# A change to a kernel

A Trainium2 kernel in raw Bass. Each change is traced through the code before it is run; then its result is given, and at the end why.

## The inputs

From the reference program:

~~~python
kernel_name = 'mk_conv_preact_d4_conv_nchw16_02b452'
~~~

The reference program's inputs, by name, type and shape:

~~~text
x: float32 [4, 16, 512, 512]
L0_conv_blk1_w1: float32 [1, 3, 5, 5]
L0_conv_blk1_b1: float32 [1]
L0_conv_blk1_w2: float32 [1, 3, 5, 5]
L0_conv_blk1_b2: float32 [1]
L0_conv_blk1_w3: float32 [1, 3, 5, 5]
L0_conv_blk1_b3: float32 [1]
L0_conv_blk1_a: float32 []
L0_conv_blk1_b: float32 []
L0_conv_blk1_c: float32 []
L0_conv_blk2_w1: float32 [1, 3, 5, 5]
L0_conv_blk2_b1: float32 [1]
L0_conv_blk2_w2: float32 [1, 3, 5, 5]
L0_conv_blk2_b2: float32 [1]
L0_conv_blk2_w3: float32 [1, 3, 5, 5]
L0_conv_blk2_b3: float32 [1]
L0_conv_blk2_a: float32 []
L0_conv_blk2_b: float32 []
L0_conv_blk2_c: float32 []
L1_conv_weight_int8: float32 [16, 16, 3, 3]
L1_conv_scale_weight: float32 [16]
L1_conv_bias: float32 [16]
L3_conv_w_real: float32 [16, 16, 3, 3]
L3_conv_w_imag: float32 [16, 16, 3, 3]
L3_conv_b_real: float32 [16]
L3_conv_b_imag: float32 [16]
~~~

## The kernel

This version passes the check below. Parts that the changes do not touch are left out, as marked.

~~~python
from contextlib import ExitStack
from dataclasses import dataclass
import numpy as np
import concourse.bass as bass
from concourse import mybir
F32 = mybir.dt.float32
F16 = mybir.dt.float16
ALU = mybir.AluOpType
ACT = mybir.ActivationFunctionType
AX = mybir.AxisListType
NB, NC, NH, NW = 4, 16, 512, 512
PAD = 8
PW = NW + 2 * PAD
RW = 2 * PW
CP = 32 * RW
VP = 2 * CP
# ... lines 17 to 25 left out
def constants():
# ... lines 27 to 57 left out
        r, ch = p // 16, p % 16
# ... lines 59 to 107 left out
    for c8 in range(8):
        hcs[:, c8, :, c8:24:8] = np.stack([np.ones((128, 4)), np.cos(th * h), np.sin(th * h)], 2)
        for m in range(3):
            for half in range(2):
                summed[8 * m + c8::32, half, 16 * m + 8 * half + c8] = 1
# ... lines 113 to 123 left out
        self.sem, self.n = sem, 0
# ... lines 125 to 135 left out
class Kernel:
    def __init__(self, nc, top, a, k, out):
        self.nc, self.top, self.a, self.k, self.out = nc, top, a, k, out
        self.x = a["x"]
        self.xs = nc.dram_tensor("xs", (NB, NC // 2 + 1, 16, 2, 32, RW), F16).ap()
        self.ys = nc.dram_tensor("ys", (NB, NC // 2 + 1, 16, 2, 32, RW), F16).ap()
# ... lines 142 to 168 left out
    def sem(self, name):
        return self.top.enter_context(self.nc.semaphore(name))
# ... lines 171 to 173 left out
        self.sem = sem
# ... lines 175 to 202 left out
    v.wait_ge(s_pe, base + 1)
    ch.step(v, v.tensor_scalar(K.mean[:, 0:n], psum[:, 0:n], 1.0 / 128, None, ALU.mult))
    ch.step(v, v.tensor_tensor(d, mv[:, :, 0], K.mean[:, 0:n], ALU.subtract))
    ch.step(v, v.tensor_tensor(d, d, d, ALU.mult))
    marks.append(ch.step(v, v.tensor_tensor(d, d, mv[:, :, 1], ALU.add)))
    v.wait_ge(s_pe, base + 2)
    ch.step(v, v.tensor_scalar(K.f_t[1][:, 0:n], psum[:, 0:n], 1.0 / 128, None, ALU.mult))
    return marks
def spread_p(p, ch_sem, marks, K, mv, psum, n, s_pe):
    p.wait_ge(ch_sem, marks[0])
    p.matmul(psum[:, 0:n], K.ones[:, :], mv[:, :, 0], start=True, stop=True).then_inc(s_pe, 1)
    p.wait_ge(ch_sem, marks[1])
    p.matmul(psum[:, 0:n], K.ones[:, :], K.f_t[0][:, 0:n], start=True, stop=True).then_inc(s_pe, 1)
def own(v, ch, K, dst, tab, tmp):
    mine = K.pt[:, 8:16]
    each = bass.AP(tensor=mine.tensor, offset=mine.offset, ap=[list(mine.ap[0]), [0, NB], [1, 8]])
    tv = tmp[:, 0:32].rearrange("p (b g) -> p b g", g=8)
    ch.step(v, v.tensor_tensor(tv, tab[:, 0:32].rearrange("p (b g) -> p b g", g=8), each, ALU.mult))
    ch.step(v, v.tensor_reduce(dst, tv, AX.X, ALU.add))
def layer0(K):
    nc, a, k, top = K.nc, K.a, K.k, K.top
    sb, ps, sem = K.sb, K.ps, K.sem
    xs, ys, x, x1 = K.xs, K.ys, K.x, K.x1
    f_t, rstd, ones, pt = K.f_t, K.rstd, K.ones, K.pt
    cscale, cbias, wq, swq, gm, vm, sv, blhs = K.cscale, K.cbias, K.wq, K.swq, K.gm, K.vm, K.sv, K.blhs
    NU = NB * 16
    NG = 8 * NB
    with ExitStack() as ctx:
        xin = [sb(ctx, f"a_x{i}", [128, 2, 2048], F32) for i in range(2)]
        h = sb(ctx, "a_hl", [128, 8, 2, PW], F16)
        wc = [sb(ctx, f"wc{i}", [128, 2, 2, 3, 9, 32], F16) for i in range(2)]
        ast = sb(ctx, "a_st", [128, 8, 6], F32)
        am = sb(ctx, "a_mv", [128, 1, 2], F32)
        amm = sb(ctx, "a_mr", [128, 2], F32)
        ap = ps(ctx, "a_p", [128, 512])
        rep = sb(ctx, "rep", [16, 128], F32)
        w16 = sb(ctx, "w16", [16, 3, 144], F32)
        rp = sb(ctx, "rp", [128, 3, 144], F32)
        qf = sb(ctx, "qf", [128, 3, 128], F32)
        ur = sb(ctx, "ur", [128, 6, 16, 3], F32)
        ui = sb(ctx, "ui", [128, 6, 16, 3], F32)
        vf = sb(ctx, "vf", [48, 6, 48], F32)
        c2b = sb(ctx, "c2b", [128, 16], F32)
        tfb = sb(ctx, "tfb", [128, 288], F32)
        tt_ = [sb(ctx, f"c_t{i}", [128, 512], F32) for i in range(3)]
        chs = sb(ctx, "w_chs", [128, 2, 2, 64], F32)
        mw = [sb(ctx, f"w_mw{i}", [128, 2, n], F32) for i, n in enumerate((48, 80))]
        mwh = [sb(ctx, f"w_mwh{i}", [128, 2, n], F16) for i, n in enumerate((48, 80))]
        wt = [sb(ctx, f"w_wt{i}", [128, 1792], F16) for i in range(2)]
        yt = [sb(ctx, f"c_y{i}", [128, 4, 2, PW], F16) for i in range(2)]
        st = sb(ctx, "c_st", [128, 8, 6], F32)
        win = [sb(ctx, "c_w0", [128, 16, RW], F16)]
        with ExitStack() as inner:
            sel = sb(inner, "sel", [96, 3, 32, 128], F16)
            emb = sb(inner, "emb", [15, 3, 96], F32)
            tri = sb(inner, "tri", [96, 3], F32)
            wd = sb(inner, "wd", [15, 2, 3, 5], F32)
            we = sb(inner, "we", [15, 2, 3, 9], F32)
            pv = sb(inner, "pv", [128, 2, 8], F32)
            cc = sb(inner, "cc", [96, 2, 9], F32)
            cp = sb(inner, "cp", [96, 3, 2, 9], F16)
            cch = sb(inner, "cch", [96, 18], F16)
            c2 = sb(inner, "c2", [128, 32], F32)
            s0 = sb(inner, "s0", [128, 2, 2], F32)
            p1 = ps(inner, "p1", [128, 512])
            p3 = ps(inner, "p3", [128, 3, 2, 512])
        win.append(sb(ctx, "c_w1", [128, 16, RW], F16))
        pp = ps(ctx, "c_p", [128, 4, 512])
        pq = ap[:, 16:512]
# ... lines 272 to 279 stand in the diff
        c_pe, c_act, c_hi, c_lo, c_pad, c_bn, c_mm, c_ag = (sem("c_" + n) for n in ("pe", "act", "hi", "lo", "pad", "bn", "mm", "ag"))
        w_c, w_f, w_t, w_sel, w_hi = (sem("w_" + n) for n in ("c", "f", "t", "sel", "hi"))
        w_td = [sem(f"w_td{i}") for i in range(2)]
        ch = Chain(a_v)
        mark = {}
        def place(u):
# ... lines 286 to 294 stand in the diff
        def pair(b, g, slot=0, bk=0):
            return ((b * 9 + g) * 16 * 2 + slot) * CP + bk * RW
        def n_xs(i):
            return 16 * sum(2 + (r % 8 in (0, 7)) for r in range(i))
# ... lines 299 to 305 stand in the diff
            return xin[u % 2][:, 0, :].rearrange("p (g w) -> p g w", w=NW)
        def views(i):
            xr = xin[i % 2][:, :, :].rearrange("p c (r w) -> p c r w", w=NW)
            if i == 1:
                return [(xr[:, c], yt[c][:, :, 0, PAD:PAD + NW], yt[c][:, :, 1, PAD:PAD + NW]) for c in range(2)]
            return [(xr, *(h[:, :, l, PAD:PAD + NW].rearrange("p (c r) w -> p c r w", c=2) for l in range(2)))]
        def halves_of(i):
            return yt if i == 1 else [h[:, 4 * c:4 * c + 4] for c in range(2)]
        def wide(blk, z, var):
            if z is None:
                return p3[:, var, :, 0:288].rearrange("p h (c b d) -> p b d h c", b=2, d=9)[:, blk]
            return wc[0][:, blk, z, var].rearrange("p d (h c) -> p d h c", h=2)
        pads = [(slice(0, PAD), slice(2 * PAD, PAD, -1)), (slice(PAD + NW, PW), slice(PW - PAD - 2, PW - 2 * PAD - 2, -1))]
        d0 = f_t[0][:, 0:1]
        ve, sq, r0, t0 = (z[:, 0:1] for z in f_t[2:6])
        with nc.Block() as block:
            @block.vector
            def _(v):
                def v0(i):
                    v.wait_ge(a_ld[i % 2], 128 * (i // 2 + 1))
                    for j in range(8):
                        v.bn_stats(ast[:, j, :], xin[i % 2][:, j // 4, 512 * (j % 4):512 * (j % 4) + 512]).then_inc(a_bn, 1)
                    v.wait_ge(a_bn, 8 * (i + 1))
                    mark["m", i] = ch.step(v, v.bn_aggr(am[:, 0, :], ast[:, :, :].rearrange("p a b -> p (a b)")))
                def v1(i):
                    v.wait_ge(a_p, 2 * i + 1)
                    ch.step(v, v.tensor_scalar(amm[:, 0:1], ap[:, 0:1], 1.0 / 128, None, ALU.mult))
                    ch.step(v, v.tensor_tensor(d0, am[:, :, 0], amm[:, 0:1], ALU.subtract))
                    mark["d", i] = ch.step(v, v.scalar_tensor_tensor(d0, d0, d0, am[:, :, 1], ALU.mult, ALU.add))
                def v2(i):
                    v.wait_ge(a_p, 2 * i + 2)
                    ch.step(v, v.tensor_scalar(f_t[1][:, 0:1], ap[:, 1:2], 1.0 / 128, None, ALU.mult))
                    mark["rt", i] = root(v, ch, a_rt, i + 1, ve, sq, r0, t0, f_t[1][:, 0:1], rstd[:, 0:1], EPS5)
                    ch.step(v, v.tensor_scalar(amm[:, 1:2], rstd[:, 0:1], GS, None, ALU.mult))
                    xv = xin[i % 2][:, :, :].rearrange("p c n -> p (c n)")
                    v.tensor_scalar(xv, xv, amm[:, 0:1], amm[:, 1:2], ALU.subtract, ALU.mult).then_inc(a_g, 1)
                    v.wait_ge(a_g, i + 1)
                def v3(i):
                    v.wait_ge(a_hi, i + 1)
                    for xr, hi, lo in views(i):
                        t = v.tensor_tensor(lo, xr, hi, ALU.subtract)
                    t.then_inc(a_lo, 1)
                def taps():
                    v.wait_ge(w_ld, 320)
                    for d, runs in enumerate([[(2, 0, 5)], [(1, 0, 2), (4, 2, 1), (6, 3, 2)], [(0, 0, 2), (4, 2, 1), (7, 3, 2)]]):
                        for to, fr, n in runs:
                            mark["we"] = ch.step(v, v.tensor_tensor(
                                we[:, :, d, to:to + n], wd[:, :, d, fr:fr + n], over(pv[0:15, :, d:d + 1], [[8, 2], [0, n]]), ALU.mult))
                def square():
                    v.wait_ge(w_p, 1)
                    ch.step(v, v.tensor_copy(cc[:, :, :].rearrange("p b d -> p (b d)"), p1[0:96, 0:18]))
                    sq_ = c2[0:27, 8:26].rearrange("p (b d) -> p b d", b=2)
                    ch.step(v, v.tensor_tensor(sq_, cc[0:27], cc[0:27], ALU.mult))
                    mark["sum"] = ch.step(v, v.tensor_reduce(c2[0:27, 0:2], sq_, AX.X, ALU.add))
                def pieces():
                    v.wait_ge(w_p, 2)
                    mark["w"] = ch.step(v, v.tensor_scalar(c2[:, 2:4], p1[:, 32:34], 1e-30, None, ALU.max))
                    v.wait_ge(w_rt, 1)
                    ch.step(v, v.reciprocal(c2[:, 6:8], c2[:, 4:6]))
                    ch.step(v, v.tensor_scalar(s0[:, 0, :], c2[:, 6:8], WS, None, ALU.mult))
                    ch.step(v, v.tensor_tensor(cc[:, :, :], cc[:, :, :], over(s0[0:96, 0, :], [[1, 2], [0, 9]]), ALU.mult))
                    for z in range(3):
                        ch.step(v, v.tensor_copy(cp[:, z], cc[:, :, :]))
                        if z < 2:
                            ch.step(v, v.tensor_tensor(cc[:, :, :], cc[:, :, :], cp[:, z], ALU.subtract))
                    c18 = cch[:, :].rearrange("p (b d) -> p b d", b=2)
                    ch.step(v, v.tensor_scalar(c18, cp[:, 0], tri[:, 0:1], None, ALU.mult))
                    for z in (1, 2):
                        mark["cch"] = ch.step(v, v.scalar_tensor_tensor(c18, cp[:, z], tri[:, z:z + 1], c18, ALU.mult, ALU.add))
# ... lines 375 to 450 left out
                    ts(ui[q, 5], rr[q, 0], m0, ALU.mult, -1.0, ALU.mult)
                    for t in range(3):
                        six(ur[q, 3 + t], ui[q, 3 + t], [vf[:, f, 16 * t:16 * t + 16] for f in range(6)])
                    ts(vf[:, :, :], vf[:, :, :], sv[q, 0:1])
                    ch.step(v, v.tensor_copy(vm[:, 0], vf[:, :, :]))
                    tt(vm[:, 1], vf[:, :, :], vm[:, 0], ALU.subtract)
                    ts(blhs[:, :], blhs[:, :], sv[0:2, 0:1], ALU.mult, GS, ALU.mult)
                    ts(sv[:, 1:2], sv[:, 1:2], 1.0 / GS)
                    v.wait_ge(w_c, 16)
                def table(ht, z):
                    w0 = 8 * ht + 4 * z
                    src = [gm[:, t, :].rearrange("p (f a o) -> p f a o", a=2, o=16)[:, :, 0] if z == 0 else
                           gm[:, t, 16:96].rearrange("p (f o) -> p f o", o=16) for t in range(3)]
                    m0, m1 = (mw[z][:, r].rearrange("p (f o) -> p f o", o=16) for r in range(2))
                    v.scalar_tensor_tensor(m0, src[1], chs[:, z, 0, ht:ht + 1], src[0], ALU.mult, ALU.add).then_inc(w_f, 1)
                    v.wait_ge(w_f, w0 + 1)
                    v.scalar_tensor_tensor(m1, src[2], chs[:, z, 1, ht:ht + 1], m0, ALU.mult, ALU.add).then_inc(w_f, 1)
                    v.wait_ge(w_f, w0 + 2)
                    if ht:
                        v.wait_ge(w_t, 6 * (ht - 1) + 2 + 4 * z)
                    v.tensor_copy(mwh[z][:, 0], mw[z][:, 1]).then_inc(w_f, 1)
                    v.wait_ge(w_f, w0 + 3)
                    v.tensor_tensor(mwh[z][:, 1], mw[z][:, 1], mwh[z][:, 0], ALU.subtract).then_inc(w_f, 1)
                def halves(u, g):
                    n = 4 * u + g
                    y, tl = yt[u % 2], tt_[n % 3]
                    hi, lo = y[:, g, 0, PAD:PAD + NW], y[:, g, 1, PAD:PAD + NW]
                    v.wait_ge(c_act, n + 1)
                    if u >= 2 and g == 0:
                        v.wait_ge(c_yd[u % 2], n_ys(u))
                    elif g == 0:
                        v.wait_ge(a_sd, n_xs(2))
                    v.tensor_scalar(hi, tl[:, :], YS, None, ALU.mult).then_inc(c_hi, 1)
                    v.wait_ge(c_hi, n + 1)
                    v.scalar_tensor_tensor(lo, tl[:, :], YS, hi, ALU.mult, ALU.subtract).then_inc(c_lo, 1)
                def total(u, g):
                    blk, b, p, half = place(u)
                    n, xw, tl = 4 * u + g, xwin(u), tt_[(4 * u + g) % 3]
                    v.wait_ge(c_act, n + 1)
                    if g == 0:
                        v.wait_ge(c_xd[u % 2], 32 * ((u - NU) // 2 + 1))
                    v.tensor_tensor(xw[:, g, :], tl[:, :], xw[:, g, :], ALU.add).then_inc(c_lo, 1)
                    v.wait_ge(c_lo, n + 1)
                    if g == 0 and half == 0 and u > NU:
                        v.wait_ge(c_ag, (u - NU) // 2)
                    v.bn_stats(st[:, 4 * half + g, :], xw[:, g, :]).then_inc(c_bn, 1)
                def extremes(u, g):
                    c = 4 * (u - NU) + g
                    v.tensor_reduce(K.x1max[:, c:c + 1], xwin(u)[:, g, :], AX.X, ALU.max).then_inc(c_mm, 1)
                    v.tensor_reduce(K.x1min[:, c:c + 1], xwin(u)[:, g, :], AX.X, ALU.min).then_inc(c_mm, 1)
                def gather(u):
                    blk, b, p, half = place(u)
                    r = u - NU
                    if half == 1:
                        v.wait_ge(c_bn, 4 * (r + 1))
                        v.bn_aggr(K.mv1[:, r // 2, :], st[:, :, :].rearrange("p a b -> p (a b)")).then_inc(c_ag, 1)
                ch.step(v, v.memset(ones[:, :], 1.0))
                ch.step(v, v.memset(we[:, :, :, :], 0.0))
                mark["blhs"] = ch.step(v, v.memset(blhs[:, :], 0.0))
                v0(0), v1(0), v2(0)
                v0(1), v1(1)
                v3(0)
                v2(1)
                taps()
                square()
                v3(1)
                pieces()
                norms()
                v0(2), v1(2)
# ... lines 520 to 526 stand in the diff
                            channel_weights()
                        if (u, g) == (4, 3):
                            scaled_weights()
                        if (u, g) in ((2, 2), (3, 1)):
                            mark["v", u] = ch.n
                        if table_of(u) is not None and g % 2 == 0:
                            table(table_of(u), g // 2)
                        (total if blk else halves)(u, g)
                        if blk:
                            extremes(u, g)
                    if blk:
                        gather(u)
            @block.tensor
            def _(p):
                def p0(i):
                    p.wait_ge(a_v, mark["m", i])
                    p.matmul(ap[:, 0:1], ones[:, :], am[:, :, 0], start=True, stop=True).then_inc(a_p, 1)
                def p1_(i):
                    p.wait_ge(a_v, mark["d", i])
                    p.matmul(ap[:, 1:2], ones[:, :], d0, start=True, stop=True).then_inc(a_p, 1)
                def products(u, g):
# ... lines 548 to 557 stand in the diff
                        p.wait_ge(c_act, n - 3)
                    for di, dx in enumerate(DX):
                        for z, (wl, xl) in enumerate(((0, 0), (0, 1), (1, 0))):
                            for j in range(4):
                                bk = 4 * g + j
                                var = 0 if (half, bk) == (0, 0) else (2 if (half, bk) == (1, 15) else 1)
                                t = p.matmul(
# ... lines 565 to 570 stand in the diff
                p0(1)
                p1_(1)
                p.wait_ge(w_ld, 320)
                p.wait_ge(a_v, mark["we"])
                for d in range(3):
                    t = p.matmul(p1[0:96, 0:18], emb[:, d, :], we[:, :, d, :], start=d == 0, stop=d == 2)
                t.then_inc(w_p, 1)
                p.wait_ge(a_v, mark["sum"])
                p.matmul(p1[:, 32:34], ones[0:27, :], c2[0:27, 0:2], start=True, stop=True).then_inc(w_p, 1)
                p.wait_ge(w_sel, 16)
                p.wait_ge(a_v, mark["cch"])
                for var in range(3):
                    for col in range(32):
                        t = p.matmul(p3[:, var, col // 16, 18 * (col % 16):18 * (col % 16) + 18], sel[:, var, col, :],
                                     cch[:, :], start=True, stop=True)
                t.then_inc(w_p, 1)
                p0(2)
                p1_(2)
# ... lines 589 to 600 stand in the diff
                            p.matmul(pq[:, 0:432], rep[:, :], w16[:, :, :].rearrange("p j n -> p (j n)"), start=True, stop=True).then_inc(w13_p, 1)
                        if (u, g) == (3, 1):
                            p.wait_ge(a_v, mark["g3"])
                            p.wait_ge(a_v, mark["v", 3])
                            p.matmul(pq[:, 0:1], ones[:, :], c2b[:, 0:1], start=True, stop=True).then_inc(w13_p, 1)
            @block.scalar
            def _(s):
                def hi(i):
                    s.wait_ge(a_g, i + 1)
                    if i > 1:
                        s.wait_ge(a_sd, n_xs(i))
                    for xr, hi_, lo_ in views(i):
                        t = s.activation(hi_, xr, ACT.Copy)
                    t.then_inc(a_hi, 1)
                def evict(u, g):
                    blk, b, _, half = place(u)
                    n = 4 * u + g
                    s.wait_ge(c_pe, n + 1)
                    if n >= 3:
                        s.wait_ge(c_lo, n - 2)
                    s.activation(tt_[n % 3][:, :], pp[:, n % 4, :], ACT.Tanh,
                                 bias=cbias[:, blk:blk + 1], scale=cscale[:, blk:blk + 1]).then_inc(c_act, 1)
                for blk in range(2):
                    pre = f"L0_conv_blk{blk + 1}_"
                    for d, nm in enumerate("abc"):
                        s.dma_start(wd[:, blk, d, :], a[f"{pre}w{d + 1}"].rearrange("a k y x -> (a k y) x")).then_inc(w_ld, 16)
                        s.dma_start(pv[:, blk, d:d + 1], dram(a[pre + nm], 0, [[0, 128], [1, 1]])).then_inc(w_ld, 16)
                        s.dma_start(pv[:, blk, 3 + d:4 + d], dram(a[f"{pre}b{d + 1}"], 0, [[0, 128], [1, 1]])).then_inc(w_ld, 16)
                s.dma_start(emb[:, :, :], k["emb"]).then_inc(w_ld, 16)
                s.dma_start(tri[:, :], k["tri"]).then_inc(w_ld, 16)
                s.dma_start(sel[:, :, :, :], k["sel"]).then_inc(w_sel, 16)
                root_step(s, a_v, mark["rt", 0], a_rt, ve, sq)
                hi(0)
                root_step(s, a_v, mark["rt", 1], a_rt, ve, sq)
                hi(1)
                root_step(s, a_v, mark["w"], w_rt, c2[:, 2:4], c2[:, 4:6])
                s.wait_ge(w_p, 3)
                for blk in range(2):
                    for var in range(3):
                        s.activation(wide(blk, 0, var), wide(blk, None, var), ACT.Copy).then_inc(w_hi, 1)
# ... lines 641 to 647 stand in the diff
                            root_step(s, a_v, mark["sv"], w13_rt, c2b[:, 1:2], c2b[:, 2:3])
                        evict(u, g)
                        if st_ == 2:
                            hi(i)
            @block.gpsimd
            def _(q):
                def mirror(i):
                    q.wait_ge(a_lo, i + 1)
                    for t in yt if i == 1 else [h]:
                        hv = t[:, :, :, :].rearrange("p r l w -> p (r l) w")
                        for to, fr in pads:
                            t = q.tensor_copy(hv[:, :, to], hv[:, :, fr])
                    t.then_inc(a_pad, 1)
                def table(ht, z):
                    wx = wt[ht % 2][:, 384 * z:384 * z + 384].rearrange("p (l f r o) -> p l f r o", l=2, f=3, o=16)
                    mt = wt[ht % 2][:, 768:1792].rearrange("p (l f r o) -> p l f r o", l=2, f=4, o=16)
                    q.wait_ge(w_f, 8 * ht + 4 * z + 4)
                    if ht >= 2 and z == 0:
                        q.wait_ge(w_td[ht % 2], 16 * (ht // 2))
                    for l in range(2):
                        row = over(pt[:, 28:32], [[0, 3], [1, 4], [0, 16]])
                        if z == 0:
                            q.tensor_tensor(wx[:, l], over(mwh[0][:, l, :], [[16, 3], [0, 4], [1, 16]]), row, ALU.mult).then_inc(w_t, 1)
                            continue
                        q.tensor_tensor(wx[:, l], over(mwh[1][:, l, :], [[32, 3], [0, 4], [1, 16]]), row, ALU.mult).then_inc(w_t, 1)
                        q.tensor_tensor(mt[:, l], over(mwh[1][:, l, 16:80], [[16, 4], [0, 8], [1, 16]]),
                                        over(pt[:, 32:40], [[0, 4], [1, 8], [0, 16]]), ALU.mult).then_inc(w_t, 1)
                mirror(0)
# ... lines 676 to 682 stand in the diff
                            table(table_of(u), g // 2)
                        if u < NU:
                            hv = yt[u % 2][:, g]
                            q.wait_ge(c_lo, 4 * u + g + 1)
                            for to, fr in pads:
                                q.tensor_copy(hv[:, :, to], hv[:, :, fr]).then_inc(c_pad, 1)
            @block.sync
            def _(e):
                def load_x(i, channels=(0, 1)):
                    b, g = divmod(i, 8)
                    if i >= 2:
                        e.wait_ge(a_lo, i - 1)
                    for c, r in ((c, r) for c in channels for r in range(4)):
                        e.dma_start(xin[i % 2][:, c, NW * r:NW * r + NW],
                                    dram(x, ((b * NC + 2 * g + c) * NH + 16 * r) * NW, [[NW, 16], [64 * NW, 8], [1, NW]])).then_inc(a_ld[i % 2], 16)
                def store_xs(i):
                    b, g = divmod(i, 8)
                    e.wait_ge(a_pad, i + 1)
                    for c, gp, slot in [(0, g, 1), (1, g + 1, 0)] + [(1, 0, 0)] * (g == 0) + [(0, 8, 1)] * (g == 7):
                        e.dma_start(dram(xs, pair(b, gp, slot), [[VP, 16], [4 * RW, 8], [1, 4 * RW]]),
                                    halves_of(i)[c][:, :, :, :].rearrange("p r l w -> p (r l w)")).then_inc(a_sd, 16)
                def load(u, g):
                    blk, b, p, half = place(u)
                    src = ys if blk else xs
                    if u >= 2:
                        e.wait_ge(c_pe, 4 * (u - 2) + g + 1)
                    elif u == 1 and g == 0:
                        e.wait_ge(a_v, mark["wc"])
                    if blk:
                        r = 16 * b + 2 * min(7, p + 1) + 2
                        e.wait_ge(c_yd[0], n_ys(r))
                        e.wait_ge(c_yd[1], n_ys(r + 1))
                    else:
                        e.wait_ge(a_sd, n_xs(8 * b + min(7, p + 1) + 1))
                    for gp in (0, 1) if p == 0 else (p + 1,):
# ... lines 718 to 724 stand in the diff
                        e.wait_ge(c_mm, 8 * (r - 1))
                        e.wait_ge(c_1d[u % 2], 128 * (r // 2))
                    else:
                        e.wait_ge(a_lo, NG - 1 + u % 2)
                    for m in range(2):
                        e.dma_start(xwin(u)[m::2], rows(x, u, m, NW, NH * NW)).then_inc(c_xd[u % 2], 16)
                def store_y(u, g):
                    blk, b, p, half = place(u)
                    e.wait_ge(c_pad, 8 * u + 2 * g + 2)
                    y = yt[u % 2][:, g].rearrange("p l w -> p (l w)")
                    for m, gp, slot in [(0, p, 1), (1, p + 1, 0)] + [(1, 0, 0)] * (p == 0) + [(0, 8, 1)] * (p == 7):
                        e.dma_start(dram(ys, pair(b, gp, slot, 16 * half) + g * 4 * RW, [[RW, 4], [VP, 16], [1, RW]]), y[m::2]).then_inc(c_yd[u % 2], 16)
                def store_x1(u, g):
                    e.wait_ge(c_lo, 4 * u + g + 1)
                    blk, b, p, half = place(u)
                    for m in range(2):
                        e.dma_start(dram(x1[b], (2 * p + m) * 4 * NW + (2 * half + g // 2) * NW + g % 2 * 64 * 4 * NC * NW,
                                         [[4 * NC * NW, 64], [1, NW]]), xwin(u)[m::2, g]).then_inc(c_1d[u % 2], 16)
                def store_table(ht):
                    e.wait_ge(w_t, 6 * (ht + 1))
                    e.dma_start(K.wtab[ht], wt[ht % 2][:, :]).then_inc(w_td[ht % 2], 16)
                load_x(0)
                load_x(1)
                e.dma_start(rep[:, :], k["rep"]).then_inc(w13_ld, 16)
                e.dma_start(pt[:, :], k["pt"]).then_inc(w13_ld, 16)
                e.dma_start(w16[:, 0, :].rearrange("i (o t) -> i o t", o=16), a["L1_conv_weight_int8"].rearrange("o i y x -> i o (y x)")).then_inc(w13_ld, 16)
                for j, nm in ((1, "L3_conv_w_real"), (2, "L3_conv_w_imag")):
                    e.dma_start(w16[:, j, :], a[nm].rearrange("i o y x -> i (o y x)")).then_inc(w13_ld, 16)
                for nm, j in (("L1_conv_scale_weight", 0), ("L1_conv_bias", 1)):
                    e.dma_start(swq[:, j:j + 1], dram(a[nm], 0, [[0, 8], [1, 16], [1, 1]])).then_inc(w13_ld, 16)
                e.dma_start(K.bf[:, :], dram(a["L1_conv_bias"], 0, [[0, 128], [1, 16]])).then_inc(w13_ld, 16)
                e.dma_start(chs[:, :, :, :], k["chs"]).then_inc(w_c, 16)
                e.wait_ge(a_v, mark["blhs"])
                for j, nm in enumerate(("L3_conv_b_real", "L3_conv_b_imag")):
                    e.dma_start(blhs[j:j + 1, 0:16], a[nm].rearrange("(p n) -> p n", p=1)).then_inc(w13_ld, 16)
                store_xs(0)
                load_x(2)
                store_xs(1)
                for u in range(2):
                    for g in range(4):
                        load(u, g)
                load_x(3)
                for q in range(2):
                    e.dma_start(wc[1][q:128:2].rearrange("p a b v d c -> p (a b v d c)"),
# ... lines 769 to 777 stand in the diff
                            load(u + 2, g)
                        if u + 2 < 2 * NU and late and g == 3:
                            for gg in range(4):
                                load(u + 2, gg)
                        if blk:
# ... lines 783 to 792 stand in the diff
                    e.wait_ge(c_1d[q], 128 * (NU // 2))
                    e.wait_ge(w_td[q], 16 * 32)
def layer1(K, F):
    nc, k = K.nc, K.k
    sb, ps, sem = K.sb, K.ps, K.sem
    f_t, rstd, mean, ones, pt = K.f_t, K.rstd, K.mean, K.ones, K.pt
    swq, wq, whq, xin, d_io = K.swq, K.wq, K.whq, F.ring, F.io
    NXD, NQ, NR, AHEAD = len(F.ring), 6, 3, 7
    NI = NB * 16
    NT = 4 * NI
    with ExitStack() as ctx:
        id32 = sb(ctx, "d_id", [128, 128], F32)
        mx = sb(ctx, "d_mx", [128, 2, 32], F32)
        mxt = sb(ctx, "d_mxt", [64, 1], F32)
        mxd = sb(ctx, "d_mxd", [64, 64], F32)
        sm = sb(ctx, "d_sm", [128, 40], F32)
        qm = sb(ctx, "d_qm", [128, 4], F32)
        qr = sb(ctx, "d_qr", [128, 4], F32)
        qb = sb(ctx, "d_qb", [128, 4], F32)
        up = sb(ctx, "d_up", [128, 1], F32)
        down = sb(ctx, "d_down", [128, 1], F32)
        pp = ps(ctx, "d_pp", [128, 8, 512])
        p1, p2 = pp[:, 0, :], pp[:, 1, :]
        tq = [sb(ctx, f"d_t{i}", [128, 4, NW], F32) for i in range(NR)]
        qt = [sb(ctx, f"d_q{i}", [128, 4, NW + 2], F16) for i in range(NQ)]
        hq = [sb(ctx, f"d_h{i}", [128, 2, NW + 2], F16) for i in range(3)]
        sx = sb(ctx, "d_sx", [128, 4, NW], F32)
        sq_ = sb(ctx, "d_sq", [128, 4, NW + 2], F16)
        qs = sb(ctx, "d_qs", [128, 2, 4], F32)
        qv = sb(ctx, "d_qv", [128, 2], F32)
        st = [sb(ctx, f"d_st{i}", [128, 64, 6], F32) for i in range(2)]
        mv = sb(ctx, "d_mv", [128, NB, 2], F32)
        d_hd = [sem(f"d_hd{i}") for i in range(3)]
        d_sl, d_z, d_c, d_m = (sem("d_" + n) for n in ("sl", "z", "c", "m"))
        d_id, d_v, d_p, d_rt, d_n, d_r, d_q, d_h, d_pe, d_x, d_bn, d_ag = (
            sem("d_" + n) for n in ("idl", "v", "p", "rt", "n", "r", "q", "h", "pe", "x", "bn", "ag"))
        ch = Chain(d_v)
        mark = {}
        with nc.Block() as block:
            @block.vector
            def _(v):
                def close(n):
                    i, j = divmod(n, 4)
                    xj = xin[i % NXD][:, j, :]
                    if i < 2:
                        v.wait_ge(d_h, i + 1)
                    else:
                        v.wait_ge(d_pe, n + 1)
                    v.scalar_tensor_tensor(xj, pp[:, 4 * (i % 2) + j, :], sm[:, 3:4], xj, ALU.mult, ALU.add).then_inc(d_x, 1)
                def clip(i):
                    q = qt[i % NQ][:, :, :].rearrange("p a w -> p (a w)")
                    v.wait_ge(d_c, i + 1)
                    v.tensor_scalar(q, q, 127.0, -127.0, ALU.min, ALU.max).then_inc(d_q, 1)
                def measure(n):
                    i, j = divmod(n, 4)
                    b, g = divmod(i, 16)
                    s = st[b % 2]
                    v.wait_ge(d_x, n + 1)
                    if (g, j) == (0, 0) and b >= 2:
                        v.wait_ge(d_ag, b - 1)
                    v.bn_stats(s[:, 4 * g + j, :], xin[i % NXD][:, j, :]).then_inc(d_bn, 1)
                    if (g, j) == (15, 3):
                        v.wait_ge(d_bn, n + 1)
                        v.bn_aggr(mv[:, b, :], s[:, :, :].rearrange("p a b -> p (a b)")).then_inc(d_ag, 1)
                for t_, (tab, op, sg) in enumerate(((K.x1max, ALU.max, 1.0), (K.x1min, ALU.min, -1.0))):
                    tv = tab[:, :].rearrange("p (u h) -> p u h", h=8)
                    ch.step(v, v.tensor_reduce(mx[:, t_, :], tv, AX.X, op))
                    mark["mx"] = ch.step(v, v.tensor_scalar(mx[:, t_, :], mx[:, t_, :], sg, None, ALU.mult))
# ... lines 861 to 960 left out
            def _(s):
                def scale_in(i):
                    b, g = divmod(i, 16)
# ... lines 964 to 1001 left out
            def _(e):
                def item(t, i):
                    b, g = divmod(i, 16)
# ... lines 1005 to 1025 left out
                def halo(i):
                    b, g = divmod(i, 16)
# ... lines 1028 to 1039 left out
                    for z in range(2):
                        for t in range(2):
                            for s_, src in enumerate((above, below)):
                                p0 = 64 * z + 32 * t + 16 * s_
                                e.dma_start(hq[i % 3][p0:p0 + 16].rearrange("p a w -> p (a w)")[:, 0:2 * (NW + 2) - t],
# ... lines 1045 to 1055 left out
                for i in range(NI + 2):
# ... lines 1057 to 1062 left out
                    elif i < NI:
# ... lines 1064 to 1066 left out
def layer2(K, F):
    nc, k = K.nc, K.k
    sb, ps, sem = K.sb, K.ps, K.sem
# ... lines 1070 to 1075 left out
    with ExitStack() as ctx:
# ... lines 1077 to 1093 left out
        ch = Chain(e_v)
        mark = {}
        def cols(j):
            return max(0, 128 * j - 8), min(512, 128 * j + 136)
        with nc.Block() as block:
            @block.vector
            def _(v):
# ... lines 1101 to 1137 left out
                mark["sum"] = spread_v(v, ch, K, mv3, pv[:, 0, :], 64, e_p, 0)
# ... lines 1139 to 1151 left out
            def _(p):
                def first(i):
                    h = hl[i % 3]
                    for wb in range(4):
# ... lines 1156 to 1160 left out
                        elif i:
# ... lines 1162 to 1193 left out
                def fourth(b):
                    p.wait_ge(e_mo, 2 * b + 2)
                    for half in range(2):
                        t = p.matmul(pm[0:48, :], summed[:, half, :], mo[half][:, :], start=half == 0, stop=half == 1)
# ... lines 1198 to 1210 left out
                spread_p(p, e_v, mark["sum"], K, mv3, pv[:, 0, :], 64, e_p)
            @block.scalar
            def _(s):
                def prepare(i):
                    b, c = divmod(i, NC)
# ... lines 1216 to 1276 left out
            def _(e):
                def plane(t, i):
                    b, c = divmod(i, NC)
# ... lines 1280 to 1286 left out
                def store(i):
                    b, c = divmod(i, NC)
# ... lines 1289 to 1301 left out
def layer3(K, F):
    nc, k, out = K.nc, K.k, K.out
    sb, ps, sem = K.sb, K.ps, K.sem
# ... lines 1305 to 1310 left out
    with ExitStack() as ctx:
# ... lines 1312 to 1339 left out
        ch = Chain(f_v)
        mark = {}
# ... lines 1342 to 1345 left out
        def place(i):
            s_, b = divmod(i, NB)
            return hl[s_ % 3][:, :, b], qh[s_ % 3][:, :, b]
# ... lines 1349 to 1351 left out
        def wait_done(e, i):
            if 0 <= i < NB:
                e.wait_ge(f_os, 3 * (i + 1))
            elif i >= NB:
                e.wait_ge(f_o, i - NB + 1)
        with nc.Block() as block:
            @block.vector
            def _(v):
                def low(i):
                    n, h = item(i)[2], place(i)[0]
                    v.wait_ge(f_hi, i + 1)
                    v.tensor_tensor(h[0:n, 1, :, 0:256], par(gt[i % 3][0:n, :]), h[0:n, 0, :, 0:256], ALU.subtract).then_inc(f_lo, 1)
                def q_low(i):
                    n, qq = item(i)[2], place(i)[1]
# ... lines 1366 to 1422 left out
            def _(p):
                def turn(i):
                    n, h = item(i)[2], place(i)[0]
# ... lines 1426 to 1460 left out
                def product(i, bank, fx):
                    n = item(i)[2]
                    h, qq = place(i)
# ... lines 1464 to 1468 left out
                def half(i, f, bank, l, wl, of_q, start, stop):
                    ht = i // NB - 1
                    w, r = (wq[ht % 3], place(i)[1]) if of_q else (wx[ht % 3], place(i)[0])
# ... lines 1472 to 1484 left out
                def round1(i):
# ... lines 1486 to 1491 left out
                    for z, (l, wl) in enumerate(passes):
                        half(i, 0, 0, l, wl, False, False, False)
                        t = half(i, 1, 1, l, wl, True, z == 0, False)
                    t.then_inc(f_r, 1)
                def round2(i):
# ... lines 1497 to 1502 left out
                    for z, (l, wl) in enumerate(passes):
                        half(i, 1, 1, l, wl, False, False, z == 2)
                        t = half(i, 0, 0, l, wl, True, False, z == 2)
                    t.then_inc(f_p01, 1)
                def round3(i):
# ... lines 1508 to 1514 left out
                    for z, (l, wl) in enumerate(passes):
                        if i < NI:
                            x_ = half(i, 2, 2 + i % 2, l, wl, False, z == 0, False)
                            if z == 2:
                                x_.then_inc(f_r, 1)
                        if i > NB:
                            q_ = half(i - 1, 2, 2 + (i - 1) % 2, l, wl, True, False, z == 2)
# ... lines 1522 to 1542 left out
            def _(s):
# ... lines 1544 to 1552 left out
                def high(i):
                    n, h = item(i)[2], place(i)[0]
# ... lines 1555 to 1569 left out
                def hilbert(i):
                    n, qq = item(i)[2], place(i)[1]
# ... lines 1572 to 1716 left out
~~~

## The check

Each version is built for the chip and then run in the instruction-level simulator with its race detector on. The run must end, and the outputs must be finite and agree with the reference within bounds. A version can fail by a data race, a semaphore race, a deadlock, NaN or inf, wrong values, a read of memory that it has not written, or a refusal by the build. The simulator fills memory that was never written with NaN and refuses most reads of bytes that still belong to an earlier tile.

## Change 1, to the kernel above

~~~diff
--- before.py
+++ after.py
@@ -272,8 +272,7 @@
         w_ld, w_p, w_rt, w13_ld, w13_p, w13_rt, a_v = (sem(n) for n in ("w0_ld", "w0_p", "w0_rt", "w13_ld", "w13_p", "w13_rt", "a_v"))
         a_ld = [sem(f"a_ld{i}") for i in range(2)]
         a_sd, a_bn, a_p, a_rt, a_g, a_hi, a_lo, a_pad, w_sw = (sem("a_" + n) for n in ("sd", "bn", "p", "rt", "g", "hi", "lo", "pad", "sw"))
-        c_ld = [sem(f"c_ld{i}") for i in range(2)]
-        c_l0 = [sem(f"c_l0{i}") for i in range(2)]
+        c_ld = [[sem(f"c_ld{i}{j}") for j in range(4)] for i in range(2)]
         c_yd = [sem(f"c_yd{i}") for i in range(2)]
         c_xd = [sem(f"c_xd{i}") for i in range(2)]
         c_1d = [sem(f"c_1d{i}") for i in range(2)]
@@ -286,9 +285,13 @@
             blk, r = divmod(u, NU)
             b, q = divmod(r, 16)
             return blk, b, q // 2, q % 2
-        def stage_of(u, g):
-            nxt, half = (u + 1) // 2 + 2, u % 2
-            return (nxt, (g + 2) % 4) if nxt < NG and g // 2 == half else (None, None)
+        def first_group(i):
+            image, j = divmod(i - 3, 8)
+            return 64 * image + 4 + 7 * j if i > 2 else -2
+        steps = {first_group(i) + z: (i, z) for i in range(2, NG) for z in range(4) if first_group(i) + z >= 0}
+        loads_x = {first_group(i - 2) + 4 + 2 * c: (i, c) for i in range(4, NG) for c in range(2)}
+        def stage_of(n):
+            return steps.get(n, (None, None))
         def rows(t, u, m, row, chan):
             blk, b, p, half = place(u)
             return dram(t, b * NC * NH * NW + (2 * p + m) * chan + 256 * half * row, [[row, 64], [64 * row, 4], [1, NW]])
@@ -299,7 +302,7 @@
         def n_ys(u):
             return 16 * sum(8 + 4 * (place(r)[2] in (0, 7)) for r in range(u % 2, u, 2))
         def n_win(u):
-            return 128 * sum(1 + (place(r)[2] == 0) for r in range(u % 2, u + 1, 2) if r)
+            return 32 * sum(1 + (place(r)[2] == 0) for r in range(u % 2, u + 1, 2))
         def table_of(u):
             return u - 60 if 0 <= u - 60 < 64 else None
         def xwin(u):
@@ -520,7 +523,7 @@
                 for u in range(2 * NU):
                     blk, b, p, half = place(u)
                     for g in range(4):
-                        i, s = stage_of(u, g)
+                        i, s = stage_of(4 * u + g)
                         if i is not None:
                             (v0, v1, v2, v3)[s](i)
                         if (u, g) == (2, 3):
@@ -548,10 +551,7 @@
                     blk, b, pr, half = place(u)
                     n = 4 * u + g
                     pg, buf, wu = pp[:, n % 4, :], win[half], wc[pr % 2]
-                    if u == 0:
-                        p.wait_ge(c_l0[g // 2], 128)
-                    elif g == 0:
-                        p.wait_ge(c_ld[half], n_win(u))
+                    p.wait_ge(c_ld[half][g], n_win(u))
                     if (u, g) == (2, 0):
                         p.wait_ge(w_sw, 32)
                     if n >= 4:
@@ -565,6 +565,12 @@
                                     pg[32 * j:32 * j + 32, :], wu[:, blk, wl, var, di, :],
                                     buf[:, bk, xl * PW + PAD + dx:xl * PW + PAD + dx + NW],
                                     start=(di == 0 and z == 0), stop=(di == 8 and z == 2), tile_position=(0, 32 * j))
+                        if di == 4:
+                            i, s = stage_of(n - 1)
+                            if s == 0:
+                                p0(i)
+                            if s == 1:
+                                p1_(i)
                     t.then_inc(c_pe, 1)
                 p0(0)
                 p1_(0)
@@ -589,12 +595,7 @@
                 p.wait_ge(a_v, mark["wc"])
                 for u in range(2 * NU):
                     for g in range(4):
-                        i, s = stage_of(u, g)
                         products(u, g)
-                        if s == 0:
-                            p0(i)
-                        if s == 1:
-                            p1_(i)
                         if (u, g) == (2, 2):
                             p.wait_ge(w13_ld, 160)
                             p.wait_ge(a_v, mark["v", 2])
@@ -641,7 +642,7 @@
                 s.wait_ge(a_v, mark["wc"])
                 for u in range(2 * NU):
                     for g in range(4):
-                        i, st_ = stage_of(u, g)
+                        i, st_ = stage_of(4 * u + g)
                         if st_ == 2:
                             root_step(s, a_v, mark["rt", i], a_rt, ve, sq)
                         if (u, g) == (4, 3):
@@ -676,7 +677,7 @@
                 mirror(1)
                 for u in range(2 * NU):
                     for g in range(4):
-                        i, s = stage_of(u, g)
+                        i, s = stage_of(4 * u + g)
                         if s == 3:
                             mirror(i)
                         if table_of(u) is not None and g % 2 == 0:
@@ -718,7 +719,7 @@
                         for h8 in range(2):
                             e.dma_start(win[half][gp % 2 + 2 * h8:128:4, 4 * g:4 * g + 4].rearrange("p k w -> p (k w)"),
                                         dram(src, pair(b, gp, 0, 16 * half + 4 * g) + h8 * (8 * VP - RW),
-                                             [[CP, 16], [RW, 2], [1, 4 * RW]])).then_inc(c_ld[half] if u else c_l0[g // 2], 16)
+                                             [[CP, 16], [RW, 2], [1, 4 * RW]])).then_inc(c_ld[half][g], 16)
                 def load_res(u):
                     r = u - NU
                     if r >= 2:
@@ -769,9 +770,10 @@
                                 wc[0][1 - q:128:2].rearrange("p a b v d c -> p (a b v d c)")).then_inc(w_sw, 16)
                 for u in range(2 * NU):
                     blk, b, p, half = place(u)
-                    late = u < NU and half == 0
+                    late = u < NU and u % 16 == 2 or u == 0
                     for g in range(4):
-                        i, s = stage_of(u, g)
+                        n = 4 * u + g
+                        i, s = stage_of(n)
                         if s == 3:
                             store_xs(i)
                         if u + 2 < 2 * NU and not late:
@@ -783,10 +785,12 @@
                             store_x1(u, g)
                         else:
                             store_y(u, g)
-                        if g == 0 and NU <= u + 1 < 2 * NU:
+                        if g == 0 and NU + 2 <= u + 1 < 2 * NU:
                             load_res(u + 1)
-                        if g == 1 and u // 2 + 4 < NG:
-                            load_x(u // 2 + 4, (half,))
+                        if g == 0 and u in (NU - 4, NU - 3):
+                            load_res(u + 4)
+                        if n in loads_x:
+                            load_x(loads_x[n][0], (loads_x[n][1],))
                         if g == 2 and u and table_of(u - 1) is not None:
                             store_table(table_of(u - 1))
                 for q in range(2):
~~~

### Trace

1. Hunks in diff order.
   - `c_ld` becomes 2×4 semaphores and `c_l0` goes (four more in all).
   - `stage_of` becomes a table over the flat group n = 4u+g, with `first_group`, `steps` and `loads_x`.
   - `n_win` uses 32 instead of 128 and counts r = 0.
   - The vector, scalar, gpsimd and sync loops call `stage_of(4 * u + g)`.
   - `products` waits `c_ld[half][g]`, and p0/p1_ move inside the accumulation at `di == 4`, keyed by n-1. They write `ap`, one PSUM bank shared with `pq = ap[:, 16:512]`.
   - `load` increments `c_ld[half][g]`.
   - `late` shrinks, `load_res` for the first two residual units comes earlier, and `load_x` follows `loads_x`.

2. Window counts. `load(u,g)` issues two DMAs per gp, 32 in all, or 64 when p == 0. n_win(0) = 64, n_win(2) = 96, n_win(16) = 64+7·32+64 = 352, matching the increments. Can two loads share a count in flight? `load(u+2,g)` waits `c_pe` ≥ 4u+g+1, and products(u,g) waited for the full earlier total. Each semaphore covers one slice, win rows 4g..4g+3, which is exactly `bk = 4 * g + j`. Closed.

3. Stage table. i=2 gives n=0 (v2), 1 (v3); its v0 and v1 stay in the preamble. i=3: 4..7. i=4: 11..14. i=10: 53..56. i=11: 68..71. i=31: 224..227. Keys never collide, since the step is 7 and the length 4.

4. `loads_x`: i=4 at n=2 and 4; i=5 at 8, 10; i=6 at 15, 17; i=31 at 214, 216. Does `load_x(i)` wait on something later? It waits `a_lo` ≥ i-1, from v3(i-2) at first_group(i-2)+3, one group earlier. Sync has already passed `store_y` of that group. v0(4) at n=11 needs a_ld[0] = 384, which is 128 each from images 0, 2 and 4. Closed.

5. Can `load(u+2,g)` wait for an xs store that sync issues later? Unit 2 needs i=2 (stored at n=1) and is loaded at n=3 because u=0 is late. Unit 4 needs i=3 (n=7), loaded at n=11. Unit 6 needs i=4 (n=14), at n=16. Unit 12 needs i=7 (n=35), at n=40. Unit 16 needs i=9 (n=49), at n=56. Unit 18 needs i=10 (n=56), at n=64. Unit 20 needs i=11 (n=71), at n=75. The pattern repeats with period 64, so there is no self-wait. For i > 1, `hi(i)` waits `n_xs(i)` before store i can exist, so the `a_sd` totals that are waited for are not filled early by a later store.

6. Block 1 entry. `load(64,g)` at u=62 is no longer late; it waits `c_pe` ≥ 249+g and the y stores of units 0..3. `load_res(64)` at n=240 waits a_lo ≥ 31 and `load_res(65)` at n=244 waits 32; v3(31) is at n=227, so xin is free. `load_res(66)` still comes at u=65. Units 64, 65 and 66.. are each loaded once, so c_xd totals hold.

7. p0/p1_ timing. For i=4: v0 at vector n=11, p0 inside products(12), v1 at vector 12, p1_ inside products(13), v2 at vector 13. p0 waits `mark["m", 4]`, set at vector 11, and products(12) before that point needs only its window load and evict(8). There is no cycle. The scalar root at n=13 precedes evict(13) and needs v2, which needs p1_ in the middle of products(13), before `c_pe`. Closed. The last stage 1 is n=225, so the n-1 offset loses nothing.

8. Does p0 in the middle of an accumulation harm it? `pg` lies in `pp`, four full banks; `ap` is another bank. The Trainium skill says `first_mm` clears bits only in its own bank and the quadrants it writes, and that matmuls complete in program order. The open group in `pg` is untouched.

9. Shared bank `ap`/`pq`. The first pq matmul follows products(10) and waits `mark["v", 2]`, past v2(3) at n=6. The second follows products(13) and waits `mark["v", 3]`, taken after v2(4) at vector 13. Those writes come after the vector's reads of ap.

10. The opposite direction: can p0/p1_ write `ap` while the vector reads `pq`? `channel_weights()` runs at vector n=11, after v0(4). p0(4) waits only for v0(4), so nothing printed orders its write of ap[:,0:1] after the reads in `channel_weights`. Formerly i=4 ran at n=14..17, later than that call. Likewise `scaled_weights()` runs at vector n=19 after v1(5), and p1_(5) in products(20) waits only for v1(5).

11. Weight of step 10. The bytes are disjoint: columns 0 and 1 against columns from 16. The skill's PSUM page says that different addresses in one bank and quadrant still collide if accessed at once. The bodies of `channel_weights` and `scaled_weights` are left out, so the place and length of their pq reads cannot be set.
    On time, p0(4) comes after all of products(11) (108 matmuls of 512 columns) and over half of products(12). At ideal four-way column overlap that is about 27·0.215 ≈ 5.8 µs plus 3.2 µs; run serially it is several times longer. After evict(10) the vector does halves(10) and eight bn_stats of 512, perhaps 6 to 8 µs, then the read. Overlap is possible only if the array tiles overlap ideally. p1_(5) has about one product's length of slack after p0(5).

12. Other sharing. `d0`, `am` and `amm` are rewritten by a later image only after its predecessor's stages, in vector order. p1_(i)'s read of `d0` is followed by v2(i)'s wait for `a_p`, before v0(i+1). h is reused after `hi` waits `a_sd`. All closed.

13. Weighing. Counts, loads, stages and early residual loads close. No fault is certain. The riskiest new access is the PE write to ap[:,0:1] or ap[:,1:2] near the vector's pq reads. Disjoint columns mean no byte race, and a bank conflict would need overlap in time that the matmul lengths make unlikely. The accumulation itself is closed by `pp` and `ap` lying in different banks. The forecast is a pass, with a bank conflict as the main alternative.

Verdict before the run: it passes the check (chance of passing: 66 in 100).

### Result

The version failed with a data race.

~~~text
PsumBankConflict: PSUM bank conflict (core 0): PE WRITE(a_p) and the earlier DVE READ(a_p) both use PSUM bank 0, partitions 0-31, and nothing orders them: the earlier instruction is DVE instruction #157 and engine PE is only synchronized with DVE instructions through #156.
Prior Instruction I-356 : DVE TensorCopy wait:S[w13_p]>=1 out=[dt.float32@rp_set:[[432, 128], [1, 432]]] in=[dt.float32@a_p_set+16:[[512, 128], [1, 432]]]  update:S[a_v]++1
Current Instruction I-6968 :  PE Matmult wait:S[a_v]>=85 out=[dt.float32@a_p_set:[[512, 128], [1, 1]]] in=[dt.float32@a_mv_set:[[2, 128], [2, 1]], dt.float32@ones_set:[[128, 128], [1, 128]]] start_tensor_calc=True stop_tensor_calc=True tile_size=(128, 128) tile_position=(0, 0)  update:S[a_p]++1
~~~

## Trying a fix

Step 10 found it: DVE #157, I-356, is likely `channel_weights`' `pq` read; I-6968 is `p0(4)`, released at `a_v` 85 by #156, `v0(4)`'s last. Both calls must precede their image's `v0`: merely preceding `v1(5)` would leave `p0(5)` unordered against `scaled_weights`.

~~~diff
--- before.py
+++ after.py
@@ -525,10 +525,10 @@
                     for g in range(4):
                         i, s = stage_of(4 * u + g)
+                        if (u, g) == (2, 3):
+                            channel_weights()
+                        if (u, g) == (4, 2):
+                            scaled_weights()
                         if i is not None:
                             (v0, v1, v2, v3)[s](i)
-                        if (u, g) == (2, 3):
-                            channel_weights()
-                        if (u, g) == (4, 3):
-                            scaled_weights()
                         if (u, g) in ((2, 2), (3, 1)):
                             mark["v", u] = ch.n
~~~

The waits of `p0(4)` and `p0(5)` now cover both `pq` readers, and neither helper interrupts an image's stages. The first needs only `products(10)`'s `pq` result. The second needs scalar's root before `evict(19)`; reaching it requires `evict(18)`, hence `halves(15)` and `products(18)`, all before or independent of the moved call. Left-out helper bodies and later faults hidden by this early stop remain the risk, but a pass is favoured. Chance of passing: 77 in 100.

The patched version passed the check.

The pass confirms both moved calls together; neither was tested alone, nor was the patched version run on a chip. It cures the fault, giving up `p0(4)`'s freedom to overlap `channel_weights()`. "Both calls must precede their image's `v0`" is too strong: PE waits on marks taken after the calls could supply the order too. The bodies of both helpers are wholly or partly left out, so what they read and await, apart from I-356, is inferred.

## Why change 1 failed

The checker's rule for two different engines is same bank, same 32-partition quadrant, unordered; disjoint columns do not help. Before the change, image 4 used n=14 to 17 and image 5 n=22 to 25, so image 4's marks followed `channel_weights()` at n=11 and image 5's followed `scaled_weights()` at n=19. The Trainium skill's PSUM page has the chip raise an error and corrupt reads when such accesses overlap. PE can already be waiting when `bn_aggr` releases it, and the copy comes next on the vector; harm depends on timing (not run).

The trace in hindsight. Steps 11 and 13 went wrong. Step 10 had found the very pair: "nothing printed orders its write of ap[:,0:1] after the reads in `channel_weights`". Step 11 then set a time estimate against it, and step 13 closed it as "unlikely". The check asks whether anything orders the two accesses, so durations could not close it.

The estimate was unsound too, since it assumed that the vector keeps pace with PE. `p.wait_ge(c_act, n - 3)` lets products(12) start after evict(8), and `s.wait_ge(c_lo, n - 2)` ties evict(8) only to `c_lo` ≥ 6. The vector may therefore be several groups behind, with PE held at `p0(4)`.

The second place in step 10, `p1_(5)` against `scaled_weights()` at n=19, likely has the same fault; no run shows it. In the patched version that call comes at n=18, before `v0(5)`, so the marks for both `p0(5)` and `p1_(5)` follow it.

To carry over. When a change moves an engine's PSUM read or write, check every read or write by another engine of the same bank and 32-partition quadrant, other columns included, for a semaphore path that orders the two, in either direction. Do not close a missing path with estimated durations.
